# A change to a kernel

A Trainium2 kernel in raw Bass. Each change is traced through the code before it is run; then its result is given, and at the end why.

## The inputs

From the reference program:

~~~python
kernel_name = 'mk_early_fusion_d4_tok_img1024_r4_4bd99d'
~~~

The reference program's inputs, by name, type and shape:

~~~text
x: float32 [32, 3, 96, 96]
txt: float32 [32, 77, 256]
L0_tok_W: float32 [256, 768]
L0_tok_b: float32 [256]
L0_attn_Wq: float32 [256, 256]
L0_attn_bq: float32 [256]
L0_attn_Wk: float32 [256, 256]
L0_attn_bk: float32 [256]
L0_attn_Wv: float32 [256, 256]
L0_attn_bv: float32 [256]
L0_attn_Wo: float32 [256, 256]
L0_attn_bo: float32 [256]
L0_ffn_router_w: float32 [256, 16]
L0_ffn_router_b: float32 [16]
L0_ffn_w_gate: float32 [16, 256, 352]
L0_ffn_w_up: float32 [16, 256, 352]
L0_ffn_w_down: float32 [16, 352, 256]
L0_ffn_sw_gate: float32 [256, 352]
L0_ffn_sw_up: float32 [256, 352]
L0_ffn_sw_down: float32 [352, 256]
L1_attn_f_in_w: float32 [1024, 256]
L1_attn_f_conv_w: float32 [512, 4]
L1_attn_f_conv_b: float32 [512]
L1_attn_f_xproj_w: float32 [48, 512]
L1_attn_f_dt_w: float32 [512, 16]
L1_attn_f_dt_b: float32 [512]
L1_attn_f_A_log: float32 [512, 16]
L1_attn_f_D: float32 [512]
L1_attn_f_out_w: float32 [256, 512]
L1_attn_b_in_w: float32 [1024, 256]
L1_attn_b_conv_w: float32 [512, 4]
L1_attn_b_conv_b: float32 [512]
L1_attn_b_xproj_w: float32 [48, 512]
L1_attn_b_dt_w: float32 [512, 16]
L1_attn_b_dt_b: float32 [512]
L1_attn_b_A_log: float32 [512, 16]
L1_attn_b_D: float32 [512]
L1_attn_b_out_w: float32 [256, 512]
L1_ffn_fast_b: float32 [16, 16]
L1_ffn_w_fc: float32 [1024, 256]
L1_ffn_w_proj: float32 [256, 1024]
L1_ffn_u: float32 [1024, 16]
L1_ffn_v: float32 [16, 256]
L1_ffn_gate: float32 []
L2_attn_W_Q: float32 [256, 256]
L2_attn_W_K: float32 [256, 256]
L2_attn_W_V: float32 [256, 256]
L2_ffn_Wr: float32 [256, 8]
L2_ffn_br: float32 [8]
L2_ffn_W1: float32 [8, 256, 1024]
L2_ffn_b1: float32 [8, 1024]
L2_ffn_W2: float32 [8, 1024, 256]
L2_ffn_b2: float32 [8, 256]
L3_attn_time_decay: float32 [256]
L3_attn_time_first: float32 [256]
L3_attn_w_tk: float32 [256, 256]
L3_attn_w_tv: float32 [256, 256]
L3_attn_w_tr: float32 [256, 256]
L3_attn_w_ck: float32 [256, 1024]
L3_attn_w_cv: float32 [1024, 256]
L3_attn_w_cr: float32 [256, 256]
L3_attn_ln1_g: float32 [256]
L3_attn_ln1_b: float32 [256]
L3_attn_ln2_g: float32 [256]
L3_attn_ln2_b: float32 [256]
L3_attn_mix_k: float32 [1, 1, 256]
L3_attn_mix_v: float32 [1, 1, 256]
L3_attn_mix_r: float32 [1, 1, 256]
L3_attn_cmix_k: float32 [1, 1, 256]
L3_attn_cmix_r: float32 [1, 1, 256]
L3_ffn_w_q: float32 [2048, 256]
L3_ffn_keys: float32 [8, 64, 2, 128]
L3_ffn_expert_down: float32 [4096, 256]
L3_ffn_expert_up: float32 [4096, 256]
L3_ffn_norm_w: float32 [256]
~~~

## The kernel

This version passes the check below. Parts that the changes do not touch are left out, as marked.

~~~python
from collections import namedtuple
from contextlib import ExitStack
import numpy as np
import concourse.bass as bass
from concourse import mybir
F32 = mybir.dt.float32
BF16 = mybir.dt.bfloat16
U32 = mybir.dt.uint32
I32 = mybir.dt.int32
ALU = mybir.AluOpType
ACT = mybir.ActivationFunctionType
AX = mybir.AxisListType
P = 128
B = 32
GRID = 6
IMG = GRID * GRID
TXT = 77
N = IMG + TXT
T = B * N
D = 256
DK = D // P
GB = 4
# ... lines 23 to 28 stand in the diff
        self.nc, self.name, self.stack, self.sems = nc, name, ExitStack(), []
# ... lines 30 to 33 left out
    def sbuf(self, name, shape, dt=F32):
        return self.stack.enter_context(self.nc.sbuf_tensor(f"{self.name}_{name}", shape, dt))
    def psum(self, name, shape=(P, 512), dt=F32):
        return self.stack.enter_context(self.nc.psum_tensor(f"{self.name}_{name}", list(shape), dt))
    def sem(self, name):
        s = self.stack.enter_context(self.nc.semaphore(f"{self.name}_{name}"))
        self.sems.append(s)
# ... lines 41 to 60 left out
class Norm:
    def __init__(self, st, mean_ps, var_ps, name="ln", width=GT, square=None, out=None):
        self.mean_ps, self.var_ps, self.width = mean_ps, var_ps, width
        self.centred = st.sbuf(f"{name}_centred", [P, DK, width])
        self.square = square or st.sbuf(f"{name}_square", [P, DK, width])
        self.log_var = st.sbuf(f"{name}_log_var", [P, width])
        self.rstd = st.sbuf(f"{name}_rstd", [P, width])
        self.out = out or st.sbuf(f"{name}_out", [P, DK, width])
        self.mean_ready = st.sem(f"{name}_mean_ready")
        self.centred_ready = st.sem(f"{name}_centred_ready")
        self.square_ready = st.sem(f"{name}_square_ready")
        self.var_ready = st.sem(f"{name}_var_ready")
        self.log_ready = st.sem(f"{name}_log_ready")
        self.rstd_ready = st.sem(f"{name}_rstd_ready")
        self.ready = st.sem(f"{name}_ready")
    def tensor_mean(self, nc, pe, ones, x):
        for k in range(DK):
            mm = nc.tensor.matmul(self.mean_ps[:, 0:self.width], ones[:, :], x(k), start=(k == 0), stop=(k == DK - 1))
        mm.then_inc(self.mean_ready, 1)
    def tensor_var(self, nc, pe, ones, at=1):
        pe.wait_ge(self.square_ready, at)
        for k in range(DK):
            mm = nc.tensor.matmul(self.var_ps[:, 0:self.width], ones[:, :], self.square[:, k, :],
                                  start=(k == 0), stop=(k == DK - 1))
        mm.then_inc(self.var_ready, 1)
    def scalar(self, nc, act, eps_col, at=1):
        act.wait_ge(self.centred_ready, at)
        nc.scalar.activation(self.square[:, :, :], self.centred[:, :, :], ACT.Square).then_inc(self.square_ready, 1)
        self.scalar_root(nc, act, eps_col, at)
    def scalar_root(self, nc, act, eps_col, at=1):
        act.wait_ge(self.var_ready, at)
        nc.scalar.activation(self.log_var[:, :], self.var_ps[:, 0:self.width], ACT.Ln, bias=eps_col[:, 0:1])\
            .then_inc(self.log_ready, 1)
        act.wait_ge(self.log_ready, at)
        nc.scalar.activation(self.rstd[:, :], self.log_var[:, :], ACT.Exp, scale=-0.5).then_inc(self.rstd_ready, 1)
# ... lines 96 to 103 left out
    def vector_scale(self, nc, dve, at=1):
        dve.wait_ge(self.rstd_ready, at)
        dve.wait_ge(self.centred_ready, at)
        nc.vector.tensor_tensor(self.out[:, :, :], self.centred[:, :, :],
                                self.rstd[:, :].unsqueeze(1).to_broadcast([P, DK, self.width]),
                                ALU.mult).then_inc(self.ready, 1)
def constants(nc, c):
    with Stage(nc, "const") as st:
        zero_done, done = st.sem("zero"), st.sem("done")
# ... lines 113 to 123 left out
def tok_and_l0_attn(nc, h, c, h_text, patches, w_t, bias, wq, wk, wv, wo, biases, cos, sin, even):
    H, HD = 16, 16
    UNITS = GB * 4
# ... lines 127 to 130 left out
    with Stage(nc, "at0") as st:
# ... lines 132 to 137 left out
        ps = [st.psum(f"ps{i}") for i in range(8)]
        S_BANK, T_BANK, C_BANK, A_BANK, B_BANK = (0, 1, 2, 3), 4, 5, 6, 7
        norm = Norm(st, ps[A_BANK], ps[B_BANK])
# ... lines 141 to 159 left out
        CB = 8
        with Stage(nc, "tok") as tk:
# ... lines 162 to 166 left out
            with nc.Block() as block:
# ... lines 168 to 193 left out
                def _(act):
# ... lines 195 to 200 left out
                    for i in range(B // CB):
                        for m in range(DK):
                            act.wait_ge(mm_done, 2 * i + m + 1)
                            dst = h[:, m, :].rearrange("p (b n) -> p b n", n=N)[:, i * CB:(i + 1) * CB, 0:IMG]
# ... lines 205 to 216 left out
        with nc.Block(no_gpsimd_drain=True) as block:
            @block.tensor
            def _(pe):
                def mean(f):
                    if f:
                        pe.wait_ge(v_done, 4 * (f - 1) + 2)
                    norm.tensor_mean(nc, pe, c["ones"], lambda k: h[:, k, group_cols(f)])
# ... lines 224 to 226 left out
                    norm.tensor_var(nc, pe, c["ones"], f + 1)
# ... lines 228 to 337 left out
            def _(act):
                def squares(f):
                    act.wait_ge(norm.centred_ready, f + 1)
                    if f:
                        act.wait_ge(norm.var_ready, f)
                    nc.scalar.activation(norm.square[:, :, :], norm.centred[:, :, :], ACT.Square).then_inc(norm.square_ready, 1)
# ... lines 344 to 356 left out
                def exps(u):
# ... lines 358 to 360 left out
                    for j in range(4):
                        nc.scalar.activation(ex[:, u % NE, j * N:(j + 1) * N], ps[S_BANK[u % 4]][0:N, j * N:(j + 1) * N], ACT.Exp,
                                             scale=-1.0, bias=mn[:, u % UNITS, j:j + 1]).then_inc(ex_done, 1)
# ... lines 364 to 399 left out
            def _(pool):
                def scale(f):
# ... lines 402 to 437 left out
            def _(dve):
                def centre(f):
                    if f:
                        dve.wait_ge(norm.ready, f)
                        dve.wait_ge(norm.square_ready, f)
                    norm.vector_centre(nc, dve, h[:, :, group_cols(f)], f + 1)
# ... lines 444 to 519 left out
        ps = [st.psum(f"ps{i}") for i in range(8)]
        S_BANK, N_BANK, Q_BANK, V_BANK = 0, 1, (2, 3, 4, 5), (6, 7)
        norm = Norm(st, ps[N_BANK], ps[N_BANK])
# ... lines 523 to 552 left out
        def live(g):
            return 0 <= g < GROUPS
# ... lines 555 to 611 left out
                        norm.tensor_mean(nc, pe, c["ones"], lambda k: h[:, k, group_cols(i)])
# ... lines 613 to 617 left out
                        norm.tensor_var(nc, pe, c["ones"], i + 1)
# ... lines 619 to 701 left out
def moe(nc, h, c, router_w, router_b, gate_up, down, slots_in, slots_out, share, from_slot):
# ... lines 703 to 713 left out
    FULL = NT - 1
    LAST = TILES[-1][1]
    with Stage(nc, "moe") as st:
        ps = [st.psum(f"ps{i}") for i in range(8)]
# ... lines 718 to 728 left out
        with Stage(nc, "rt") as sr:
# ... lines 730 to 771 left out
                        def mean(g):
                            if g >= NW:
                                pe.wait_ge(log_done, g - NW + 1)
                            for k in range(DK):
                                mm = nc.tensor.matmul(NORM_BANK[g % NW][:, 0:GT], c["ones"][:, :], h[:, k, g * GT:(g + 1) * GT],
                                                      start=(k == 0), stop=(k == DK - 1))
                            mm.then_inc(mean_mm, 1)
# ... lines 779 to 781 left out
                                mm = nc.tensor.matmul(NORM_BANK[g % NW][:, 0:GT], c["ones"][:, :], square[g % NW][:, k, :],
                                                      start=(k == 0), stop=(k == DK - 1))
# ... lines 784 to 839 left out
                        def centre(g):
                            dve.wait_ge(mean_mm, g + 1)
                            nc.vector.tensor_tensor(centred[g % NW][:, :, :], h[:, :, g * GT:(g + 1) * GT],
                                                    NORM_BANK[g % NW][:, 0:GT].unsqueeze(1).to_broadcast([P, DK, GT]), ALU.subtract)\
                                .then_inc(centred_done, 1)
# ... lines 845 to 860 left out
            with Stage(nc, "ch") as sc:
# ... lines 862 to 879 left out
                UNITS = [(g, f) for g in range(GROUPS) for f in range(NF)]
# ... lines 881 to 1152 left out
def mamba(nc, h, c, params, slots_out, share, from_slot):
    INNER = params[0]["in_t"].shape[1] // 2
    IB = INNER // P
    S = params[0]["a_log"].shape[2]
    R = params[0]["dt_t"].shape[0]
    TAPS = params[0]["conv_w"].shape[2]
# ... lines 1159 to 1180 left out
    with Stage(nc, "ssm_late") as sl, Stage(nc, "ssm_rows_in") as sg, Stage(nc, "ssm") as st:
# ... lines 1182 to 1191 left out
        through = [st.sbuf(f"through{d}", [P, IB, P]) for d in range(2)]
        one = st.sbuf("one", [P, 1])
        ps = [st.psum(f"ps{i}") for i in range(8)]
        Y_BANK, A_BANK, HS_BANK, XZ = ps[0:4], ps[4:6], ps[6], ps[7]
        norm = Norm(st, XZ, XZ)
# ... lines 1197 to 1280 left out
        def run(parts):
# ... lines 1282 to 1287 left out
            with nc.Block(no_gpsimd_drain=True) as block:
# ... lines 1289 to 1328 left out
                            norm.tensor_mean(nc, pe, c["ones"], lambda k: h[:, k, hf.norm_in])
                        if hf.norm_in is not None and i == VAR:
                            norm.tensor_var(nc, pe, c["ones"], hf.norms + 1)
# ... lines 1332 to 1539 left out
                def _(dve):
# ... lines 1541 to 1563 left out
                    def tap(hf, m, t):
                        f = 1 - hf.d
                        src, dst = rows(XZ[:, 0:GT]), rows(conv[:, m, :])
                        src, dst = ((src[:, :, 0:N - t], dst[:, :, t:N]) if f == 0 else
# ... lines 1568 to 1650 left out
def l1_ffn(nc, h, c, w_fc, w_proj, u_t, v, fast_b, gate):
    HID, RANK = w_fc.shape[0], v.shape[0]
    HB = HID // P
    with Stage(nc, "l1f") as st:
        ps = [st.psum(f"ps{i}") for i in range(8)]
        wfcT = st.sbuf("wfcT", [P, DK, HID])
        wprojT = st.sbuf("wprojT", [P, HB, D])
        with Stage(nc, "l1w") as sw:
# ... lines 1659 to 1671 left out
            with nc.Block() as block:
# ... lines 1673 to 1701 left out
                def _(act):
# ... lines 1703 to 1712 left out
                    for i in range(HB + DK * HB // 4):
# ... lines 1714 to 1720 left out
                        if i < HB:
                            dst = wfcT[:, i // 4, (i % 4) * 256:(i % 4) * 256 + 256]
# ... lines 1723 to 1755 left out
        norm = Norm(st, ps[0], ps[1])
        relu = st.sbuf("relu", [P, 2, GT])
        act2 = st.sbuf("act2", [P, HB, GT])
        fc_done, relu_done, sq_done, proj_done, res_done = (
            st.sem(x) for x in ("fc_done", "relu_done", "sq_done", "proj_done", "res_done"))
        def live(g):
            return 0 <= g < GROUPS
# ... lines 1763 to 1787 left out
                        norm.tensor_mean(nc, pe, c["ones"], lambda k: h[:, k, group_cols(i)])
# ... lines 1789 to 1794 left out
                        norm.tensor_var(nc, pe, c["ones"], i + 1)
# ... lines 1796 to 1841 left out
def l2_ffn(nc, h, c, wr, br, w1, b1, w2, b2, row_expert):
# ... lines 1843 to 1845 left out
    WB = 4
    XB = 4
    AHEAD = 3
    with Stage(nc, "ex2") as st:
        ps = [st.psum(f"ps{i}") for i in range(8)]
# ... lines 1851 to 1853 left out
        B1 = [st.sbuf(f"b1_{i}", [P, HB]) for i in range(WB)]
        B2 = [st.sbuf(f"b2_{i}", [P, DK]) for i in range(WB)]
# ... lines 1856 to 1860 left out
        centred = st.sbuf("centred", [P, DK, GT])
        square = st.sbuf("square", [P, DK, GT])
        log_var = st.sbuf("log_var", [P, GT])
        rstd = st.sbuf("rstd", [P, GT])
# ... lines 1865 to 1874 left out
        with nc.Block() as block:
# ... lines 1876 to 1900 left out
            def _(pe):
                def mean(g):
                    if g >= 2:
                        pe.wait_ge(s["score_done"], g - 1)
                    for k in range(DK):
                        mm = nc.tensor.matmul(LN_BANK[g % 2][:, 0:GT], c["ones"][:, :], h[:, k, group_cols(g)],
                                              start=(k == 0), stop=(k == DK - 1))
                    mm.then_inc(s["mean_mm"], 1)
# ... lines 1909 to 1911 left out
                        mm = nc.tensor.matmul(LN_BANK[g % 2][:, 0:GT], c["ones"][:, :], square[:, k, :],
                                              start=(k == 0), stop=(k == DK - 1))
# ... lines 1914 to 1963 left out
            def _(act):
                def squares(g):
                    act.wait_ge(s["centre_done"], g + 1)
                    nc.scalar.activation(square[:, :, :], centred[:, :, :], ACT.Square).then_inc(s["square_done"], 1)
# ... lines 1968 to 1991 left out
            def _(dve):
                def centre(g):
                    if g:
                        dve.wait_ge(s["square_done"], g)
                    dve.wait_ge(s["mean_mm"], g + 1)
                    nc.vector.tensor_tensor(centred[:, :, :], h[:, :, group_cols(g)],
                                            LN_BANK[g % 2][:, 0:GT].unsqueeze(1).to_broadcast([P, DK, GT]), ALU.subtract)\
                        .then_inc(s["centre_done"], 1)
                def scale(g):
# ... lines 2001 to 2044 left out
        st.clear(pool_dmas=True)
FAR = -1e38
def rwkv(nc, h, c, wk, wv, wr, ck, cv, cr, cols):
    HID = ck.shape[1]
    HB = HID // P
    NC = 11
    DECAY, FIRST, G1, B1, G2, B2, MK, MV, MR, CK, CR = range(NC)
    MIXES = (MK, MV, MR, CK, CR)
    with Stage(nc, "rw_late") as sl, Stage(nc, "rw") as st:
# ... lines 2054 to 2057 left out
        col = st.sbuf("cols", [P, NC, DK])
        rest = st.sbuf("rest", [P, NC, DK])
        first_neg = st.sbuf("first_neg", [P, DK])
# ... lines 2061 to 2069 stand in the diff
        mixed = st.sbuf("mixed", [P, 5, DK, GT])
# ... lines 2071 to 2084 left out
        names = ("loaded", "set", "rested", "h1_done", "back_done", "mix_done", "k_mm", "v_mm", "r_mm", "k_done", "v_done",
# ... lines 2086 to 2092 stand in the diff
            def _(sp):
                sp.dma_start(col[:, :, :], cols).then_inc(s["loaded"], 16)
                for dst, src in ((W["wk"], wk), (W["wv"], wv), (W["wr"], wr)):
                    sp.dma_start(dst[:, :, :], src.rearrange("(k p) n -> p k n", p=P)).then_inc(s["loaded"], 16)
                for dst, src in ((W["cr"], cr), (w_ck, ck), (w_cv, cv)):
                    sp.dma_start(dst[:, :, :], src.rearrange("(k p) n -> p k n", p=P)).then_inc(late, 16)
# ... lines 2099 to 2104 stand in the diff
                nc.gpsimd.memset(AAp[:, :, :, :], 0.0)
                nc.gpsimd.memset(drift[:, :, :, :], 0.0).then_inc(s["set"], 1)
            @block.vector
            def _(dve):
                dve.wait_ge(s["loaded"], 64)
                nc.vector.tensor_scalar(rest[:, :, :], col[:, :, :], -1.0, 1.0, ALU.mult, ALU.add).then_inc(s["rested"], 1)
                nc.vector.tensor_scalar(first_neg[:, :], col[:, FIRST, :], -1.0, None, ALU.mult).then_inc(s["rested"], 1)
                dve.wait_ge(s["set"], 1)
                for k in range(DK):
                    nc.vector.tensor_scalar(drift[:, k, :, 1:N + 1], drift[:, k, :, 1:N + 1], col[:, DECAY, k:k + 1], None,
# ... lines 2115 to 2124 left out
        def live(g):
            return 0 <= g < GROUPS
# ... lines 2127 to 2134 stand in the diff
                        if i == 0 and g:
# ... lines 2136 to 2141 left out
                        mm.then_inc(done, 1)
                def hidden(g, m):
                    pe.wait_ge(s["mix2_done"], 2 * DK * g + DK)
# ... lines 2145 to 2167 left out
                for i in range(GROUPS + 2):
                    early, mid, late_ = i, i - 1, i - 2
                    if i == 2:
# ... lines 2171 to 2177 stand in the diff
                    if live(late_):
                        hidden(late_, 0)
                        hidden(late_, 1)
                    if live(early):
                        norms[0].tensor_var(nc, pe, c["ones"], early + 1)
                    if live(late_):
# ... lines 2184 to 2198 stand in the diff
                    if live(mid):
                        pe.wait_ge(s["x2_done"], mid + 1)
                        if mid:
                            pe.wait_ge(norms[2].log_ready, mid)
                        norms[2].tensor_mean(nc, pe, c["ones"], lambda k: d1[:, k, :])
                    if live(late_):
                        channel_out(late_, 1, range(HB // 2))
                    if live(mid):
                        norms[2].tensor_var(nc, pe, c["ones"], mid + 1)
                    if live(early):
                        project(early, 0, "wk", s["k_mm"])
                    if live(late_):
# ... lines 2211 to 2214 left out
            def _(act):
# ... lines 2216 to 2221 left out
                def channel(g, m):
                    if live(g):
                        for n in (m, m + 1):
# ... lines 2225 to 2234 stand in the diff
                        nc.scalar.activation(rows(back[:, i, k, :])[:, :, 1:N], rows(h1[:, k, :])[:, :, 0:N - 1],
                                             ACT.Copy, scale=rest[:, MIXES[i], k:k + 1]).then_inc(s["back_done"], 1)
                def shifted_channel(g, i):
                    act.wait_ge(s["h2_done"], DK * (g + 1))
                    for k in range(DK):
                        nc.scalar.activation(rows(back[:, i, k, :])[:, :, 1:N], rows(h2[:, k, :])[:, :, 0:N - 1],
                                             ACT.Copy, scale=rest[:, MIXES[i], k:k + 1]).then_inc(s["back2_done"], 1)
                def decays(g, k):
                    act.wait_ge(s["d1_done"], DK * g + k + 1)
                    nc.scalar.activation(d1[:, k, :], d1[:, k, :], ACT.Exp).then_inc(s["a_done"], 1)
                    act.wait_ge(s["d2_done"], DK * g + k + 1)
                    nc.scalar.activation(d2[:, k, :], d2[:, k, :], ACT.Exp).then_inc(s["a_done"], 1)
# ... lines 2247 to 2268 left out
                for i in range(GROUPS + 2):
                    early, mid, late_ = i, i - 1, i - 2
                    if live(early):
                        squares(0, early)
                    if live(mid):
                        decays(mid, 0)
                        decays(mid, 1)
# ... lines 2276 to 2281 stand in the diff
                            if mid:
                                act.wait_ge(s["aap_done"], DK * mid)
                            nc.scalar.activation(aa[:, k, :], s_[:, k, :], ACT.Ln).then_inc(s["ln_done"], 1)
# ... lines 2285 to 2292 stand in the diff
                    if live(late_):
                        channel_gate(late_)
# ... lines 2295 to 2302 stand in the diff
                    if live(mid):
                        squares(2, mid)
                    if live(early):
                        shifted(early, 1)
                    if live(mid):
                        norms[2].scalar_root(nc, act, c["eps"], mid + 1)
# ... lines 2309 to 2332 left out
            def _(dve):
# ... lines 2334 to 2339 stand in the diff
                    dve.wait_ge(norms[0].centred_ready, g + 1)
                    if g >= 2:
                        dve.wait_ge(s["x2_done"], g - 1)
# ... lines 2343 to 2354 stand in the diff
                    if g:
                        dve.wait_ge((s["k_mm"], s["v_mm"], s["r_mm"])[i], DK * g)
                    for k in range(DK):
                        dve.wait_ge(s["back_done"], DK * (3 * g + i) + k + 1)
                        nc.vector.scalar_tensor_tensor(out=mixed[:, i, k, :], in0=h1[:, k, :],
                                                       scalar=col[:, MIXES[i], k:k + 1], in1=back[:, i, k, :],
                                                       op0=ALU.mult, op1=ALU.add).then_inc(s["mix_done"], 1)
                def mix_channel(g, i):
                    dve.wait_ge(s["h2_done"], DK * (g + 1))
# ... lines 2364 to 2373 left out
                    nc.vector.tensor_tensor(cg[:, k, :], cg[:, k, :], ps[O_BANK[k]][:, 0:GT], ALU.mult).then_inc(s["sk_done"], 1)
# ... lines 2375 to 2446 left out
                for i in range(GROUPS + 3):
                    early, mid, late_ = i, i - 1, i - 2
# ... lines 2449 to 2451 left out
                    if live(early):
                        centre(0, early, h[:, :, group_cols(early)])
# ... lines 2454 to 2456 left out
                    if live(late_ - 1):
                        output(late_ - 1, 1)
# ... lines 2459 to 2462 left out
                        input_scale(early)
# ... lines 2464 to 2472 stand in the diff
                        past(mid, 0)
# ... lines 2474 to 2476 left out
                        mixed_rows(mid)
# ... lines 2478 to 2485 stand in the diff
                    if live(early):
# ... lines 2487 to 2492 left out
                    if live(late_):
                        output(late_, 0)
                    if live(mid):
# ... lines 2496 to 2502 stand in the diff
                        mix_channel(mid, 3)
# ... lines 2504 to 2506 left out
def peer(nc, h, c, wq, keys_t, down_t, up, norm_w, out):
# ... lines 2508 to 2510 left out
    PB = 2
    PT = PB * N
# ... lines 2513 to 2516 left out
    with Stage(nc, "peer_out") as so, Stage(nc, "peer") as st:
        out_sent = so.sem("out_sent")
        big_in = so.sem("big_in")
        ps = [st.psum(f"ps{i}") for i in range(8)]
        kq = st.sbuf("kq", [P, DK, SETS * KEYS])
        down = st.sbuf("down", [P, DK, EB, P])
# ... lines 2523 to 2556 stand in the diff
        w_q = room[:, 0:SETS * D].rearrange("p (s d) -> p s d", s=SETS)
# ... lines 2558 to 2581 left out
        hot_parts = st.sbuf("hot_parts", [P, HB, CHUNK, 3, PB * EB], BF16)
# ... lines 2583 to 2593 stand in the diff
                    nc.vector.max(top[:, b, i, :], ps[first + 2 * b + i // HEADS][0:N, (i % HEADS) * KEYS:(i % HEADS + 1) * KEYS])\
                        .then_inc(s["top_done"], 1)
                for i in range(SETS):
                    dve.wait_ge(s["top_done"], k * (PB * SETS) + SETS * b + i + 1)
                    nc.vector.max_index(idx[:, b, i, :], top[:, b, i, :],
                                        ps[first + 2 * b + i // HEADS][0:N, (i % HEADS) * KEYS:(i % HEADS + 1) * KEYS])\
                        .then_inc(s["idx_done"], 1)
                sets = top[:, b, :, :].rearrange("p (h s) k -> p h s k", s=2)
                nc.vector.tensor_tensor(pair[:, b, :, :, :], sets[:, :, 0, :].unsqueeze(3).to_broadcast([N, HEADS, TOP, TOP]),
                                        sets[:, :, 1, :].unsqueeze(2).to_broadcast([N, HEADS, TOP, TOP]), ALU.add)\
                    .then_inc(s["pair_done"], 1)
# ... lines 2605 to 2662 left out
        def steps(backs, fronts, afters):
            with nc.Block(no_gpsimd_drain=True) as block:
# ... lines 2665 to 2675 left out
                def _(pe):
# ... lines 2677 to 2701 left out
                    def keyed(m):
                        for half in range(2):
# ... lines 2704 to 2706 left out
                                                      w_q[:, i, m * P:(m + 1) * P], keys[:, i, :], start=True, stop=True)
# ... lines 2708 to 2721 stand in the diff
                        hidden(0, i)
# ... lines 2723 to 2725 left out
                    for k in range(len(backs)):
# ... lines 2727 to 2731 left out
                                weights(k, i - LAG)
# ... lines 2733 to 2739 stand in the diff
                        if fronts[k] is not None:
                            similarities(pe, k + 1)
                        if afters[k] is not None:
                            norm.tensor_var(nc, pe, c["ones"], k + 3)
                        for m in range(DK):
                            for j in range(EB):
                                if m == 0 and j % J == 0:
                                    pe.wait_ge(s["wgt_done"], k * HU + j // J + 1)
# ... lines 2748 to 2755 stand in the diff
                        act.wait_ge(s["t_done"], k + 1)
                        if k:
                            act.wait_ge(s["cols_done"], k * NC)
                        nc.scalar.activation(codes16[:, :, :, :].rearrange("p a n d -> p (a n) d"),
                                             ps[7][:, 0:2 * N].unsqueeze(2).to_broadcast([P, 2 * N, 2]), ACT.Copy).then_inc(s["ct_done"], 1)
                        nc.scalar.activation(parts[:, :, 0, :], ps[7][:, 2 * N:3 * N].unsqueeze(2).to_broadcast([P, N, 2]), ACT.Copy)\
# ... lines 2762 to 2769 left out
                    def gelu(k, i):
                        act.wait_ge(s["hid_mm"], k * HU + i + 1)
# ... lines 2772 to 2782 stand in the diff
                    for i in range(HU - KEPT, HU):
                        gelu(0, i)
                    for k in range(len(backs)):
# ... lines 2786 to 2791 left out
                        for ch in range(HU - LAG if k else 0, NC):
# ... lines 2793 to 2805 stand in the diff
                            pool.wait_ge(s["cols_done"], k * NC)
                        nc.gpsimd.tensor_tensor(rest[:, :], value[:, :], parts[:, :, 0, 0], ALU.subtract).then_inc(s["rest_done"], 1)
                        pool.wait_ge(s["rest_done"], k + 1)
                        nc.gpsimd.tensor_copy(parts[:, :, 1, :], rest[:, :].unsqueeze(2).to_broadcast([P, N, 2])).then_inc(s["part_done"], 1)
                        pool.wait_ge(s["part_done"], 2 * k + 1)
                        nc.gpsimd.tensor_tensor(parts[:, :, 2, :], rest[:, :].unsqueeze(2).to_broadcast([P, N, 2]), parts[:, :, 1, :],
# ... lines 2812 to 2819 left out
                def _(dve):
                    def compared(k, ch):
# ... lines 2822 to 2829 left out
                        for i, (hot, width, done) in enumerate(((hot_rows[:, at % HB], P, "rows_done"), (hot_cols[:, at % 2], PB * EB, "hot_done"))):
                            shape = [P, n, width // 2, 2]
                            nc.vector.tensor_tensor(hot[:, 0:n, :].rearrange("p t (e d) -> p t e d", d=2),
                                                    ramp16[:, 0:width].rearrange("p (e d) -> p e d", d=2).unsqueeze(1).to_broadcast(shape),
                                                    codes16[:, i, t0:t0 + n, :].unsqueeze(2).to_broadcast(shape), ALU.is_equal)\
                                .then_inc(s[done], 1)
                    def weighted(k, ch):
# ... lines 2837 to 2843 left out
                        nc.vector.tensor_tensor(hot_parts[:, at % HB, 0:n, :, :].rearrange("p t i (e d) -> p t i e d", d=2),
                                                hot_cols[:, at % 2, 0:n, :].rearrange("p t (e d) -> p t e d", d=2).unsqueeze(2)
# ... lines 2846 to 2865 stand in the diff
                        for ch in range(NC):
# ... lines 2867 to 2869 left out
                        if fronts[k] is not None:
# ... lines 2871 to 2879 stand in the diff
            st.clear()
        after = lambda g: pair_cols(g) if g < STEPS else None
# ... lines 2882 to 2925 left out
def layout(I):
# ... lines 2927 to 2931 left out
    out["tok"] = dict(h_text=text.reshape(T, DK, P).transpose(2, 1, 0), patches=px, w_t=feature_blocks(I["L0_tok_W"].T),
                      bias=feature_cols(I["L0_tok_b"]))
# ... lines 2934 to 2990 left out
~~~

## The check

Each version is built for the chip and then run in the instruction-level simulator with its race detector on. The run must end, and the outputs must be finite and agree with the reference within bounds. A version can fail by a data race, a semaphore race, a deadlock, NaN or inf, wrong values, a read of memory that it has not written, or a refusal by the build. The simulator fills memory that was never written with NaN and refuses most reads of bytes that still belong to an earlier tile.

## Change 1, to the kernel above

~~~diff
--- before.py
+++ after.py
@@ -23,6 +23,7 @@
 GT = GB * N
 GROUPS = B // GB
 LN_EPS = 1e-5
+RMS_EPS = 1e-6
 EXP_LN = "natural_log_exp_and_others"
 class Stage:
     def __init__(self, nc, name):
@@ -2061,9 +2062,10 @@
         ps = [st.psum(f"ps{i}") for i in range(8)]
         T_BANK, C_BANK, O_BANK = (2, 3), (4, 5), (6, 7)
         x = st.sbuf("x", [P, 2, DK, GT])
-        norms = [Norm(st, ps[0], ps[0], "ln0", out=x)]
-        norms.append(Norm(st, ps[0], ps[0], "ln1", square=norms[0].square))
-        norms.append(Norm(st, ps[1], ps[1], "ln2"))
+        norms = {0: Norm(st, ps[0], ps[0], "ln0", out=x), 2: Norm(st, ps[1], ps[1], "ln2")}
+        log_again, rstd_again = (st.sbuf(f"{x_}_again", [P, GT]) for x_ in ("log", "rstd"))
+        eps_again = st.sbuf("eps_again", [P, 1])
+        normed_again = st.sbuf("normed_again", [P, DK, GT])
         h1 = st.sbuf("h1", [P, DK, GT])
         h2 = st.sbuf("h2", [P, DK, GT])
         back = st.sbuf("back", [P, 5, DK, GT])
@@ -2086,7 +2088,7 @@
                  "M_done", "d1_done", "d2_done", "a_done", "s_done", "ln_done", "pp_done", "dl_done", "min_done", "e_done",
                  "ev_done", "aa_done", "aap_done", "diff_done", "gate_done", "rg_done", "gd_done", "y_done", "ry_done", "x2_done",
                  "x3_done", "h2_done", "back2_done", "mix2_done", "c_mm", "relu_done", "sq_done", "cr_mm", "cg_done", "cv_mm",
-                 "sk_done", "res_done")
+                 "sk_done", "res_done", "log_again_done", "rstd_again_done", "again_done")
         s = {name: st.sem(name) for name in names}
         with nc.Block() as block:
             @block.sync
@@ -2099,6 +2101,7 @@
                 sp.wait_ge(s["loaded"], 64)
             @block.gpsimd
             def _(pool):
+                nc.gpsimd.memset(eps_again[:, :], LN_EPS * LN_EPS)
                 nc.gpsimd.memset(back[:, :, :, :], 0.0)
                 nc.gpsimd.memset(kp[:, :, :, :, :], 0.0)
                 nc.gpsimd.memset(PPp[:, :, :, :], FAR)
@@ -2127,8 +2130,6 @@
         with nc.Block(no_gpsimd_drain=True) as block:
             @block.tensor
             def _(pe):
-                def mean(j, g, ap):
-                    norms[j].tensor_mean(nc, pe, c["ones"], ap)
                 def project(g, i, x, done):
                     pe.wait_ge(s["mix_done"], DK * (3 * g + i + 1))
                     for m in range(DK):
@@ -2171,7 +2172,7 @@
                         pe.wait_ge(late, 48)
                     if live(early):
                         if early:
-                            pe.wait_ge(norms[1].log_ready, early)
+                            pe.wait_ge(s["log_again_done"], early)
                         norms[0].tensor_mean(nc, pe, c["ones"], lambda k: h[:, k, group_cols(early)])
                     if live(mid):
                         project(mid, 2, "wr", s["r_mm"])
@@ -2184,15 +2185,8 @@
                         channel_gate(late_)
                         hidden(late_, 2)
                         hidden(late_, 3)
-                    if live(early):
-                        pe.wait_ge(norms[0].ready, early + 1)
-                        norms[1].tensor_mean(nc, pe, c["ones"], lambda k: x[:, early % 2, k, :])
-                    if live(late_):
                         hidden(late_, 4)
                         hidden(late_, 5)
-                    if live(early):
-                        norms[1].tensor_var(nc, pe, c["ones"], early + 1)
-                    if live(late_):
                         hidden(late_, 6)
                         hidden(late_, 7)
                         channel_out(late_, 0, range(HB))
@@ -2225,10 +2219,17 @@
                             rectify(g, n)
                 def squares(j, g):
                     act.wait_ge(norms[j].centred_ready, g + 1)
-                    if j == 0 and g:
-                        act.wait_ge(norms[1].var_ready, g)
+                    if g:
+                        act.wait_ge(norms[j].var_ready, g)
                     nc.scalar.activation(norms[j].square[:, :, :], norms[j].centred[:, :, :], ACT.Square)\
                         .then_inc(norms[j].square_ready, 1)
+                def root_again(g):
+                    nc.scalar.activation(log_again[:, :], ps[0][:, 0:GT], ACT.Ln, bias=eps_again[:, 0:1], scale=1.0 + LN_EPS)\
+                        .then_inc(s["log_again_done"], 1)
+                    act.wait_ge(s["log_again_done"], g + 1)
+                    if g:
+                        act.wait_ge(s["again_done"], g)
+                    nc.scalar.activation(rstd_again[:, :], log_again[:, :], ACT.Exp, scale=-0.5).then_inc(s["rstd_again_done"], 1)
                 def shifted(g, i):
                     act.wait_ge(s["h1_done"], DK * (g + 1))
                     for k in range(DK):
@@ -2276,6 +2277,7 @@
                     channel(late_, 0)
                     if live(early):
                         norms[0].scalar_root(nc, act, c["eps"], early + 1)
+                        root_again(early)
                     if live(mid):
                         for k in range(DK):
                             act.wait_ge(s["s_done"], DK * mid + k + 1)
@@ -2285,8 +2287,6 @@
                     channel(late_, 2)
                     if live(mid):
                         weights(mid, 0)
-                    if live(early):
-                        squares(1, early)
                     if live(mid):
                         weights(mid, 1)
                     channel(late_, 4)
@@ -2295,8 +2295,6 @@
                     if live(mid):
                         gates(mid)
                     nc.scalar.preload_act_table_set(EXP_LN)
-                    if live(early):
-                        norms[1].scalar_root(nc, act, c["eps"], early + 1)
                     channel(late_, 6)
                     if live(early):
                         shifted(early, 0)
@@ -2334,6 +2332,8 @@
                 def centre(j, g, ap):
                     if g:
                         dve.wait_ge(norms[j].ready, g)
+                    if j == 0 and g:
+                        dve.wait_ge(s["again_done"], g)
                     norms[j].vector_centre(nc, dve, ap, g + 1)
                 def input_scale(g):
                     dve.wait_ge(norms[0].rstd_ready, g + 1)
@@ -2343,12 +2343,18 @@
                     nc.vector.tensor_tensor(x[:, g % 2, :, :], norms[0].centred[:, :, :],
                                             norms[0].rstd[:, :].unsqueeze(1).to_broadcast([P, DK, GT]), ALU.mult)\
                         .then_inc(norms[0].ready, 1)
-                def scaled(g, norm, dst, gain, bias, done, free, count):
-                    dve.wait_ge(norm.ready, g + 1)
+                def norm_again(g):
+                    dve.wait_ge(norms[0].centred_ready, g + 1)
+                    dve.wait_ge(s["rstd_again_done"], g + 1)
+                    nc.vector.tensor_tensor(normed_again[:, :, :], norms[0].centred[:, :, :],
+                                            rstd_again[:, :].unsqueeze(1).to_broadcast([P, DK, GT]), ALU.mult)\
+                        .then_inc(s["again_done"], 1)
+                def scaled(g, ready, src, dst, gain, bias, done, free, count):
+                    dve.wait_ge(ready, g + 1)
                     if g:
                         dve.wait_ge(free, count)
                     for k in range(DK):
-                        nc.vector.tensor_scalar(dst[:, k, :], norm.out[:, k, :], col[:, gain, k:k + 1],
+                        nc.vector.tensor_scalar(dst[:, k, :], src[:, k, :], col[:, gain, k:k + 1],
                                                 col[:, bias, k:k + 1], ALU.mult, ALU.add).then_inc(done, 1)
                 def mix(g, i):
                     dve.wait_ge(s["h1_done"], DK * (g + 1))
@@ -2464,9 +2470,6 @@
                     if live(mid):
                         lags(mid, 0)
                         lags(mid, 1)
-                    if live(early):
-                        dve.wait_ge(norms[0].ready, early + 1)
-                        centre(1, early, x[:, early % 2, :, :])
                     if live(mid):
                         averages(mid, 0)
                         averages(mid, 1)
@@ -2478,8 +2481,8 @@
                     if live(early):
                         if early:
                             dve.wait_ge(s["h1_done"], DK * early)
-                        norms[1].vector_scale(nc, dve, early + 1)
-                        scaled(early, norms[1], h1, G1, B1, s["h1_done"], s["mix_done"], DK * 3 * early)
+                        norm_again(early)
+                        scaled(early, s["again_done"], normed_again, h1, G1, B1, s["h1_done"], s["mix_done"], DK * 3 * early)
                     if live(mid):
                         dve.wait_ge(s["x2_done"], mid + 1)
                         centre(2, mid, d1[:, :, :])
@@ -2496,7 +2499,7 @@
                         if mid:
                             dve.wait_ge(s["h2_done"], DK * mid)
                         norms[2].vector_scale(nc, dve, mid + 1)
-                        scaled(mid, norms[2], h2, G2, B2, s["h2_done"], s["mix2_done"], 2 * DK * mid)
+                        scaled(mid, norms[2].ready, norms[2].out, h2, G2, B2, s["h2_done"], s["mix2_done"], 2 * DK * mid)
                     if live(early):
                         mix(early, 2)
                     if live(mid):
@@ -2523,34 +2526,29 @@
         w_up = st.sbuf("up", [P, EB, D])
         nw = st.sbuf("nw", [P, DK])
         ramp = st.sbuf("ramp", [P, P])
-        eps6 = st.sbuf("eps6", [P, 1])
-        norm = Norm(st, ps[0], ps[0], "ln", PT)
-        log2, rms = norm.log_var, norm.rstd
+        eps_both = st.sbuf("eps_both", [P, 1])
         xn = st.sbuf("xn", [P, DK, PT])
-        names = ("sq2", "ms_mm", "log2_done", "rms_done", "xn_done", "sim_mm", "top_done", "idx_done", "pair_done", "best_done", "at_done",
+        norm = Norm(st, ps[0], ps[0], "ln", PT, out=xn)
+        names = ("xn_done", "sim_mm", "top_done", "idx_done", "pair_done", "best_done", "at_done",
                  "split_done", "hit_done", "mul_done", "sel_done", "u_done", "bits_done", "code_done", "t_done", "ct_done",
                  "hid_mm", "gelu_done", "ramp_done", "rows_done", "hot_done", "rest_done", "part_done", "cols_done", "g_mm", "evac_done", "wgt_done", "up_mm", "res_done")
         s = {x: st.sem(x) for x in names}
         def pair_cols(g):
             return bass.ds(g * PT, PT)
-        def second_moment(pe, k):
-            pe.wait_ge(s["sq2"], k + 1)
+        def inverse_root(act, k):
+            act.wait_ge(norm.centred_ready, k + 1)
+            nc.scalar.activation(norm.square[:, :, :], norm.centred[:, :, :], ACT.Square).then_inc(norm.square_ready, 1)
+            act.wait_ge(norm.var_ready, k + 1)
+            nc.scalar.activation(norm.log_var[:, :], ps[0][:, 0:PT], ACT.Ln, bias=eps_both[:, 0:1], scale=1.0 + RMS_EPS)\
+                .then_inc(norm.log_ready, 1)
+            act.wait_ge(norm.log_ready, k + 1)
+            nc.scalar.activation(norm.rstd[:, :], norm.log_var[:, :], ACT.Exp, scale=-0.5).then_inc(norm.rstd_ready, 1)
+        def scaled_input(dve, normed):
+            dve.wait_ge(norm.centred_ready, normed)
+            dve.wait_ge(norm.rstd_ready, normed)
             for m in range(DK):
-                mm = nc.tensor.matmul(ps[0][:, 0:PT], c["ones"][:, :], norm.square[:, m, :], start=(m == 0), stop=(m == DK - 1))
-            mm.then_inc(s["ms_mm"], 1)
-        def root_mean_square(act, k):
-            act.wait_ge(norm.ready, k + 1)
-            nc.scalar.activation(norm.square[:, :, :], norm.out[:, :, :], ACT.Square).then_inc(s["sq2"], 1)
-            act.wait_ge(s["ms_mm"], k + 1)
-            nc.scalar.activation(log2[:, :], ps[0][:, 0:PT], ACT.Ln, bias=eps6[:, 0:1]).then_inc(s["log2_done"], 1)
-            act.wait_ge(s["log2_done"], k + 1)
-            nc.scalar.activation(rms[:, :], log2[:, :], ACT.Exp, scale=-0.5).then_inc(s["rms_done"], 1)
-        def scaled_input(dve, normed):
-            dve.wait_ge(norm.ready, normed)
-            dve.wait_ge(s["rms_done"], normed)
-            for m in range(DK):
-                nc.vector.scalar_tensor_tensor(out=xn[:, m, :], in0=norm.out[:, m, :], scalar=nw[:, m:m + 1],
-                                               in1=rms[:, :], op0=ALU.mult, op1=ALU.mult).then_inc(s["xn_done"], 1)
+                nc.vector.scalar_tensor_tensor(out=xn[:, m, :], in0=norm.centred[:, m, :], scalar=nw[:, m:m + 1],
+                                               in1=norm.rstd[:, :], op0=ALU.mult, op1=ALU.mult).then_inc(s["xn_done"], 1)
         loaded, set_, kq_mm, kq_done = (st.sem(x) for x in ("loaded", "set", "kq_mm", "kq_done"))
         hid = st.sbuf("hid", [P, EB, PT])
         room = hid[:, :, :].rearrange("p j n -> p (j n)")
@@ -2583,11 +2581,9 @@
         J = 2
         HU = EB // J
         NC = len(CHUNKS)
-        def best_experts(dve, k, normed):
+        def best_experts(dve, k):
             first = 1 if k else 4
             for b in range(PB):
-                if b and normed is not None:
-                    norm.vector_scale(nc, dve, normed)
                 for i in range(SETS):
                     if i % HEADS == 0:
                         dve.wait_ge(s["sim_mm"], k * (2 * PB) + 2 * b + i // HEADS + 1)
@@ -2708,14 +2704,12 @@
                             mm.then_inc(kq_mm, 1)
                     norm.tensor_mean(nc, pe, c["ones"], lambda m: h[:, m, pair_cols(0)])
                     norm.tensor_var(nc, pe, c["ones"], 1)
-                    second_moment(pe, 0)
-                    pe.wait_ge(s["log2_done"], 1)
+                    pe.wait_ge(norm.log_ready, 1)
                     norm.tensor_mean(nc, pe, c["ones"], lambda m: h[:, m, pair_cols(1)])
                     pe.wait_ge(loaded, 48)
                     keyed(0)
                     norm.tensor_var(nc, pe, c["ones"], 2)
                     keyed(1)
-                    second_moment(pe, 1)
                     similarities(pe, 0)
                     pe.wait_ge(big_in, 32)
                     for i in range(HU - KEPT):
@@ -2733,7 +2727,7 @@
                         for ch in range(HU - LAG if k else 0, NC):
                             weights(k, ch)
                         if afters[k] is not None:
-                            pe.wait_ge(s["log2_done"], k + 2)
+                            pe.wait_ge(norm.log_ready, k + 2)
                             norm.tensor_mean(nc, pe, c["ones"], lambda m: h[:, m, afters[k]])
                         pe.wait_ge(s["gelu_done"], (k + 1) * HU)
                         pe.wait_ge(s["evac_done"], (k + 1) * NC)
@@ -2748,8 +2742,6 @@
                                 mm = nc.tensor.matmul(ps[5 + m][:, 0:PT], w_up[:, j, m * P:(m + 1) * P], hid[:, j, :],
                                                       start=(j == 0), stop=(j == EB - 1))
                             mm.then_inc(s["up_mm"], 1)
-                            if afters[k] is not None and m == 0:
-                                second_moment(pe, k + 2)
                 @block.scalar
                 def _(act):
                     def turned_codes(k):
@@ -2772,11 +2764,9 @@
                         nc.scalar.activation(hid[:, i * J:(i + 1) * J, :].rearrange("p j n -> p (j n)"),
                                              ps[1 + i % 3][:, 0:J * PT], ACT.Gelu).then_inc(s["gelu_done"], 1)
                     nc.scalar.preload_act_table_set(EXP_LN)
+                    act.wait_ge(set_, 2)
                     for i in range(2):
-                        norm.scalar(nc, act, c["eps"], i + 1)
-                        if i == 0:
-                            act.wait_ge(set_, 2)
-                        root_mean_square(act, i)
+                        inverse_root(act, i)
                     for i in range(HU - KEPT):
                         gelu(0, i)
                     turned_codes(0)
@@ -2793,13 +2783,12 @@
                             evacuate(k, ch)
                         if afters[k] is not None:
                             nc.scalar.preload_act_table_set(EXP_LN)
-                            norm.scalar(nc, act, c["eps"], k + 3)
-                            root_mean_square(act, k + 2)
+                            inverse_root(act, k + 2)
                 @block.gpsimd
                 def _(pool):
                     nc.gpsimd.iota(ramp[:, :], pattern=[[1, P]], base=0, channel_multiplier=0,
                                    allow_small_or_imprecise_dtypes=True).then_inc(set_, 1)
-                    nc.gpsimd.memset(eps6[:, :], 1e-6).then_inc(set_, 1)
+                    nc.gpsimd.memset(eps_both[:, :], RMS_EPS * LN_EPS).then_inc(set_, 1)
                     for k in range(len(backs)):
                         pool.wait_ge(s["ct_done"], 3 * k + 3)
                         if k:
@@ -2846,20 +2835,18 @@
                                                 .to_broadcast(shape), parts[:, t0:t0 + n, :, :].unsqueeze(3).to_broadcast(shape), ALU.mult)\
                             .then_inc(s["cols_done"], 1)
                     norm.vector_centre(nc, dve, h[:, :, pair_cols(0)], 1)
-                    norm.vector_scale(nc, dve, 1)
                     dve.wait_ge(loaded, 48)
                     scaled_input(dve, 1)
+                    dve.wait_ge(s["xn_done"], DK)
                     norm.vector_centre(nc, dve, h[:, :, pair_cols(1)], 2)
                     for m in range(DK):
                         for half in range(2):
                             dve.wait_ge(kq_mm, 2 * m + half + 1)
                             nc.vector.tensor_copy(kq[:, m, half * 512:(half + 1) * 512], ps[1 + 2 * m + half][:, :])\
                                 .then_inc(kq_done, 1)
-                        if m == 0:
-                            norm.vector_scale(nc, dve, 2)
                     dve.wait_ge(set_, 2)
                     nc.vector.tensor_copy(ramp16[:, :], ramp[:, :]).then_inc(s["ramp_done"], 1)
-                    best_experts(dve, 0, None)
+                    best_experts(dve, 0)
                     dve.wait_ge(s["ramp_done"], 1)
                     for k, back in enumerate(backs):
                         compared(k, 0)
@@ -2871,9 +2858,10 @@
                             dve.wait_ge(s["hid_mm"], (k + 1) * HU)
                             scaled_input(dve, k + 2)
                         if afters[k] is not None:
+                            dve.wait_ge(s["xn_done"], DK * (k + 2))
                             norm.vector_centre(nc, dve, h[:, :, afters[k]], k + 3)
                         if fronts[k] is not None:
-                            best_experts(dve, k + 1, k + 3 if afters[k] is not None else None)
+                            best_experts(dve, k + 1)
                         for m in range(DK):
                             dve.wait_ge(s["up_mm"], k * DK + m + 1)
                             nc.vector.tensor_tensor(h[:, m, back], h[:, m, back], ps[5 + m][:, 0:PT], ALU.add).then_inc(s["res_done"], 1)
~~~

### Trace

1. Hunks in order.
- `RMS_EPS = 1e-6` is added.
- rwkv buffers: `norms` becomes a dict with keys 0 and 2. `log_again`, `rstd_again`, `eps_again` and `normed_again` are new, and the ln1 buffers go.
- rwkv semaphores: `log_again_done`, `rstd_again_done` and `again_done` are new.
- Pool: a memset of `eps_again`.
- PE: `mean` goes, the bank-0 wait becomes `log_again_done`, and the ln1 mean and variance go.
- ACT: `squares` waits on its own `var_ready`, `root_again` is added, and ln1 squares and root go.
- DVE: `centre(0)` also waits `again_done`, `norm_again` is added, `scaled` takes a semaphore and a source, and `centre(1)` goes with its `norms[0].ready` wait.
- peer: `eps6` becomes `eps_both`, `norm` has `out=xn`, `sq2`/`ms_mm`/`log2_done`/`rms_done` go, and `inverse_root` replaces two roots. `scaled_input` reads `centred` and `rstd`. PE drops `second_moment`. DVE drops `vector_scale` and waits `xn_done` before `centre`.

2. Algebra in rwkv. With variance v, ln0 gives c/sqrt(v+e), whose mean is 0 and variance v/(v+e). The second norm multiplies by 1/sqrt(v/(v+e)+e). The product is c/sqrt(v+e(v+e)) = c/sqrt((1+e)v+e²). The code has `scale=1.0 + LN_EPS` and bias `LN_EPS * LN_EPS`, and ACTIVATE computes func(scale*in+bias), as the Trainium skill's ScalarE page states. The values match.

3. Algebra in peer. The mean square is v/(v+e), plus r = 1e-6. The product is c/sqrt(v+r(v+e)) = c/sqrt((1+r)v+re). The code has `scale=1.0 + RMS_EPS` and bias `RMS_EPS * LN_EPS`. The gain `nw` still multiplies. The values match.

4. `eps_again`: who writes it before ACT reads? The Pool memset carries no increment, but it lies in the first `nc.Block()`, which is not opened with `no_gpsimd_drain`, and the read is in the second block. `back` and `kp` cross the same boundary. The block's end closes it.

5. Bank ps[0] in rwkv. Group 0: PE mean, DVE centre reads it, ACT squares, PE var after `square_ready` 1, ACT Ln, ACT Ln again. `root_again(0)` follows the `var_ready` 1 wait in `scalar_root`. Group 1 mean waits `log_again_done` 1, issued after the first Ln on the same FIFO engine. In addition `scalar_root` had itself waited `log_ready` 1 before `root_again`, so both reads are over. Group 7 waits for 7 and seven exist. Closed.

6. `log_again`: can Ln of group 1 overwrite it while Exp of group 0 reads? Ln 1 is behind `var_ready` 2, then `square_ready` 2, then `centred_ready` 2, then `dve.wait_ge(s["again_done"], g)` in `centre(0,1)`, and `again_done` 1 is behind `rstd_again_done` 1. Ordered. `rstd_again` is overwritten only after `act.wait_ge(s["again_done"], g)`. `log_var` and `rstd` of ln0 are held by the wait on `norms[0].ready` in `centre`.

7. `centred` of ln0 has three readers: the square, `input_scale` and `norm_again`. `centre(0,g)` waits `ready` g and `again_done` g, and the square is upstream of `rstd_ready`. `square` is overwritten after `var_ready` g; the shared ln1 use is gone. For j = 2, `squares(2,1)` waits `var_ready` 1, which group 0 supplied. Closed.

8. `normed_again`: at early = 1, `norm_again` overwrites what `scaled(0)` read. The line `dve.wait_ge(s["h1_done"], DK * early)` stands before it, with 2 increments from group 0. `scaled` waits `again_done` 2 before its read. At early = 7 the counts are 14 and 8. The call for ln2 passes `norms[2].ready` and `norms[2].out`, which is the old behaviour.

9. The removed `dve.wait_ge(norms[0].ready, early + 1)` also ordered later DVE reads of `x`. Does a reader of `x` in the next iteration lose its order? For groups 0 to 6, `centre(0, early+1)` waits `ready` early+1. For group 7 no such centre runs. What remains includes `scaled`'s wait on `again_done` 8, whose producer `norm_again` follows `input_scale` on DVE. The Trainium skill's PSUM page describes VectorE's queue as strict FIFO, and its VectorE page reports that an intervening op or a semaphore removes the stale read. The `x` reader itself is in left-out lines, so any wait of its own is unseen. A small risk remains, with nothing printed that makes it a race.

10. Cycle in rwkv? PE loses waits and runs `hidden(late_, 2)` to `hidden(late_, 7)` together; ACT still issues channels 0, 2, 4, 6 in that order. DVE `norm_again(g)` needs `root_again(g)`, which needs only `again_done` g from the previous iteration. PE var of early comes before the gate and hidden 2. At i = 0 only early lives: mean, centre, squares, var, both roots, `input_scale`, `norm_again`, `scaled`. It runs through. At i = 8 early is dead and every early call is guarded.

11. Peer prologue. ACT waits `set_` 2, supplied by Pool's iota and memset, which depend on nothing, so `eps_both` is written. DVE centre 1; ACT square; PE var 1; Ln; Exp; DVE `scaled_input(1)` after `loaded` 48 gives `xn_done` 2; `dve.wait_ge(s["xn_done"], DK)`; centre 2 takes mean 2, issued after `log_ready` 1. PE `keyed(0)` stands before var 2, and DVE reaches centre 2 before copying `kq`; part of `keyed` is left out, and its order against mean 2 and var 2 is unchanged. Moving the `set_` wait forward closes no loop.

12. Peer loop, k = 0. PE waits `log_ready` 2, both from the prologue, then mean 3. DVE waits `hid_mm` HU, runs `scaled_input(2)` on `rstd_ready` 2, then waits `xn_done` 4 = DK*2, exactly what two scaled inputs give. Centre 3 overwrites `centred` after its reads. ACT `inverse_root(2)` waits `centred_ready` 3; PE `tensor_var` waits `square_ready` 3. For a middle k = 5, the counts are `log_ready` 7, `xn_done` 14, `centred_ready` 8. Where `afters[k]` is None, the mean, centre, root and var are all skipped together.

13. Single peer buffers. `rstd` is rewritten by Exp k+1 only behind centre k+1, which is behind `xn_done` of the previous group. `log_var` is rewritten behind `rstd_ready` through `scaled_input`. `square` is rewritten after ACT itself waited the prior `var_ready`. `norm.out` is now `xn`, never written through `vector_scale`, so no second writer exists.

14. Did dropping `second_moment` remove an order that `hid` needed? `gelu` waits `hid_mm`, raised by PE work; the Trainium skill says matmuls start and complete in program order. The placement of later `hidden` calls is partly left out, but the removed chain covered only m = 0 of the up product, so it could not have been the guard for both halves.

15. Legality and space. `scaled_input` reads two SBUF tensors and a [P,1] scalar, all from partition 0. Ln reads PSUM from ACT. rwkv trades ln1's four buffers for fewer bytes, and peer loses `ln_out`. `xn` is defined before `norm` uses it.

16. Weighing. No certain fault was met. The riskiest new access is `norm_again`'s read of `centred`, closed by `centre`'s wait on `again_done`; in peer it is closed by `xn_done` before `vector_centre`. Residual doubt is the unseen `x` reader of group 7 and any unseen use of `norms[1]`. The forecast is a pass.

Verdict before the run: it passes the check (chance of passing: 85 in 100).

### Result

The version passed the check. It also gave the right result on a Trainium2 chip.

## Why change 1 passed

A near version failed with a data race:

~~~text
RaceCondition: Single-core race (core 0)
WRITE(peer_ln_centred) without proper synchronization with prior op READ(peer_ln_centred) which is DVE instruction #3625, but this WRITE is only synchronized with DVE instructions through #3624.
[cut]
~~~

From that version to this one:

~~~diff
--- before.py
+++ after.py
@@ -2838,4 +2838,5 @@
                     dve.wait_ge(loaded, 48)
                     scaled_input(dve, 1)
+                    dve.wait_ge(s["xn_done"], DK)
                     norm.vector_centre(nc, dve, h[:, :, pair_cols(1)], 2)
                     for m in range(DK):
@@ -2858,4 +2859,5 @@
                             scaled_input(dve, k + 2)
                         if afters[k] is not None:
+                            dve.wait_ge(s["xn_done"], DK * (k + 2))
                             norm.vector_centre(nc, dve, h[:, :, afters[k]], k + 3)
                         if fronts[k] is not None:
~~~

The easiest place to break was the single buffer `norm.centred` in peer. Before the change, `scaled_input` read `norm.out`, and `centred` was last read by `vector_scale`, whose `norm.ready` the old `scaled_input` awaited before the next centre. Now `scaled_input` reads `in0=norm.centred[:, m, :]` directly, and `norm.vector_centre(...)` overwrites that buffer next on the same engine.

The waits inside `scaled_input`, on `centred_ready` and `rstd_ready`, cover its producers, not its own reads. Two lines cover the reads: `dve.wait_ge(s["xn_done"], DK)` before the second centre, and `dve.wait_ge(s["xn_done"], DK * (k + 2))` in the loop. Each call adds DK = 2 increments, so the thresholds are 2, then 4 at k = 0, and all earlier reads must have finished.

The near version differs by exactly these two lines. Its message reports a WRITE of `peer_ln_centred` against a READ by DVE #3625, with synchronization only through #3624. The write is likely a `vector_centre` and the read likely the first `scalar_tensor_tensor` of a `scaled_input`. The message does not say which of the two places it met.

The rule comes from the message: DVE program order alone does not order this write after the read. The values hold too: `scale=1.0 + RMS_EPS` with bias `RMS_EPS * LN_EPS` is the exact composition of the two norms.

The trace in hindsight. The forecast was right. Steps 12 and 13 decided it, with `xn_done` 4 at k = 0 ahead of centre 3; step 16 names that wait for peer, though it puts the rwkv read first.

Step 10 is false in "needs only `again_done` g": `root_again` also waits `log_again_done` g+1 and follows `scalar_root`, which waits `var_ready` g+1.

Step 14 is false in "the removed chain covered only m = 0": `second_moment(pe, 0)` and `second_moment(pe, 1)` were also removed from the prologue.

Step 9 left group 7's reader of `x` to unseen lines, and step 16 an unseen use of `norms[1]`; the pass settles both for the checker. Steps 11 and 14 also rested partly on left-out lines.

To carry over. When a fusion makes a later DVE instruction read a single buffer directly, check that the next DVE overwrite of that buffer is ordered after that reader's completion, as the wait on its own completion count does here, since waits on the reader's inputs do not cover it.
